# A change to a kernel

A Trainium2 kernel in raw Bass. Each change is traced through the code before it is run; then its result is given, and at the end why.

## The inputs

From the reference program:

~~~python
kernel_name = 'mk_seq_postln_d2_jaxref_r8_f2ff0c'
~~~

The reference program's inputs, by name, type and shape:

~~~text
L0_attn_x: float32 [2, 1024, 128]
L0_attn_Wq: float32 [128, 128]
L0_attn_bq: float32 [128]
L0_attn_Wk: float32 [128, 128]
L0_attn_bk: float32 [128]
L0_attn_Wv: float32 [128, 128]
L0_attn_bv: float32 [128]
L0_attn_Wo: float32 [128, 128]
L0_attn_bo: float32 [128]
L0_ffn_Wr: float32 [128, 8]
L0_ffn_br: float32 [8]
L0_ffn_W1: float32 [8, 128, 256]
L0_ffn_b1: float32 [8, 256]
L0_ffn_W2: float32 [8, 256, 128]
L0_ffn_b2: float32 [8, 128]
L1_attn_q_a: float32 [16, 128, 64]
L1_attn_q_b: float32 [16, 64, 8]
L1_attn_k_a: float32 [16, 128, 64]
L1_attn_k_b: float32 [16, 64, 8]
L1_attn_v_w: float32 [128, 128]
L1_attn_v_b: float32 [128]
L1_attn_o_w: float32 [128, 128]
L1_attn_o_b: float32 [128]
L1_ffn_q_w: float32 [128, 128]
L1_ffn_q_b: float32 [128]
L1_ffn_k_w: float32 [128, 64]
L1_ffn_k_b: float32 [64]
L1_ffn_v_w: float32 [128, 64]
L1_ffn_v_b: float32 [64]
L1_ffn_o_w: float32 [128, 128]
L1_ffn_o_b: float32 [128]
L1_ffn_router_w: float32 [128, 8]
L1_ffn_router_b: float32 [8]
L1_ffn_w1: float32 [8, 128, 256]
L1_ffn_b1: float32 [8, 256]
L1_ffn_w2: float32 [8, 256, 128]
L1_ffn_b2: float32 [8, 128]
~~~

## The kernel

This version passes the check below. Parts that the changes do not touch are left out, as marked.

~~~python
from contextlib import ExitStack
import concourse.bass as bass
from concourse import mybir
ALU = mybir.AluOpType
ACT = mybir.ActivationFunctionType
AX = mybir.AxisListType
F32 = mybir.dt.float32
BF16 = mybir.dt.bfloat16
U32 = mybir.dt.uint32
I32 = mybir.dt.int32
P = 128
B, S, D = 2, 1024, 128
T = B * S
NT = T // P
TB = S // P
H = 16
NH = B * H
E = 8
F = 2 * D
FB = F // P
CH = 512
NCH = T // CH
TPC = CH // P
CB = NCH // B
BY_SEQUENCE = ((0, 1), (2, 3))
# ... lines 26 to 31 stand in the diff
RING = 4
QUERY_ROWS = 61
AHEAD = 2
FOURS = [range(h, h + 4) for h in range(0, H, 4)]
Q = 32
# ... lines 37 to 40 left out
class Attention:
    def __init__(self, layer, head_dim, scale_dim, causal):
# ... lines 43 to 45 left out
        self.rows = PARTS * PARTS * head_dim
# ... lines 47 to 80 left out
class Head:
# ... lines 82 to 102 left out
    def batch_of(self, c):
        return next(k for k, batch in enumerate(self.a.batches) if c in batch)
    def probs_place(self, c):
        return c if self.a.causal else c % 8
HEADS = [Head(g) for g in range(3 * NH)]
RUNS = (range(0, NH), range(NH, 3 * NH))
CHUNKS = [sum(hd.a.chunks for hd in HEADS[:g]) for g in range(3 * NH + 1)]
BATCHES = [sum(len(hd.a.batches) for hd in HEADS[:g]) for g in range(3 * NH + 1)]
GROUP = [sum(hd.ends_group for hd in HEADS[:g]) for g in range(3 * NH + 1)]
GROUPS = [[hd for hd in HEADS if GROUP[hd.g] == i] for i in range(GROUP[-1])]
ADDS = [sum(heads[0].a.adds for heads in GROUPS[:i]) for i in range(len(GROUPS) + 1)]
def pv_before(g, c):
    if not HEADS[g].a.causal and c >= 8:
        return BATCHES[g] + (c - 8) // 4 + 1
    if g == 0:
        return 0
    if HEADS[g - 1].a.causal:
        return BATCHES[g - 1] + HEADS[g - 1].batch_of(c) + 1
    return BATCHES[g - 1] + (c + 8) // 4 + 1
# ... lines 122 to 130 left out
    return (0, g, k) if g < NH else (2, g, k)
def at_unit(f, m, half):
    return (1 + 2 * f, m, half)
def units_places(f):
    return ([at_unit(f, -1, i) for i in range(IN_FRONT)]
# ... lines 136 to 144 stand in the diff
          + units_places(0)
          + [at_head(g, k) for g in RUNS[1] for k in range(len(HEADS[g].a.batches))]
          + units_places(1))
BETWEEN = {place: [] for place in PLACES}
def later(place, by):
    return PLACES[PLACES.index(place) + by]
def put(place, *steps):
    BETWEEN[place].extend(steps)
def put_attention_out(L, b, place, at=range(10)):
    c0, c1 = BY_SEQUENCE[b]
    k = 2 * L + 1
    at = [later(place, i) for i in at]
    put(at[0], ("aT", L, c0))
    put(at[1], ("aT", L, c1))
    if L == 2:
        put(at[2], ("mla", L, c0))
        put(at[3], ("mla", L, c1))
        return at[4]
    put(at[2], ("proj", L, c0))
    put(at[3], ("proj", L, c1), ("stats", k, c0))
    put(at[4], ("stats", k, c1))
    put(at[5], ("root", k, (c0, c1)))
    put(at[6], ("norm", k, c0), ("norm", k, c1))
    put(at[7], ("xT", k, c0))
    put(at[8], ("xT", k, c1))
    return at[9]
def put_routing(f, b, place, at):
    for i, step in zip(at, ("logits", "route_top", "route_exp", "route_weights", "route_gate")):
        put(later(place, i), (step, f, b))
def put_gate_sums(f, b, place, at=range(4)):
# ... lines 175 to 184 stand in the diff
        return later(place, every * n)
    put(at(0), ("qk", i))
    put(at(1), ("qk", i + 1), ("second", i))
    put(at(2), ("v", L, c), ("second", i + 1))
    put(at(3), ("third", i), ("third", i + 1))
# ... lines 190 to 194 left out
def put_stores(L, b, g, at_once, first=0):
    left = [("store", L, b, four, p) for four in range(first, len(FOURS)) for p in range(PARTS)]
    while left:
        n = at_once.pop(0) if at_once else 1
        put(at_head(g, 0), *left[:n])
        left, g = left[n:], g + 1
    return g
def put_norm(k, chunks, place, every=1):
    for c in chunks:
        put(place, ("stats", k, c))
    put(later(place, every), ("root", k, tuple(chunks)))
    for c in chunks:
        put(later(place, 2 * every), ("norm", k, c))
    return later(place, 3 * every)
put_stores(0, 1, put_stores(0, 0, 0, [], first=2), [])
for c, g in enumerate((4, 6, 8, 10)):
    put(at_head(g, 1), ("bias", 0, c))
for w in range(2):
    for quarter in range(4):
# ... lines 214 to 231 stand in the diff
    put_next_qkv(c, later(first, i + 1))
    put(later(first, i + 8), ("bias", 1, c))
put_next_qkv(2, later(first, 40))
put_next_qkv(3, at_head(32, 0))
put(at_head(36, 1), ("bias", 1, 2))
put(at_head(37, 1), ("bias", 1, 3))
put_stores(1, 1, 38, [2, 1])
place = put_attention_out(1, 0, at_head(49, 1))
put_qkv(2, 0, place)
place = put_qkv(2, 1, later(place, 3))
put_stores(2, 0, later(place, 1)[1] + 1, [2, 1])
place = put_attention_out(1, 1, at_head(65, 1), (0, 2, 4, 6, 8, 10, 12, 15, 17, 19))
put_qkv(2, 2, place, 2)
place = put_qkv(2, 3, later(place, 6), 2)
put_stores(2, 1, later(place, 1)[1] + 1, [2, 1])
place = put_attention_out(2, 0, at_head(82, 0), (0, 2, 4, 6, 8))
# ... lines 248 to 255 stand in the diff
put_routing(1, 1, first, (7, 8, 9, 11, 13))
put_gate_sums(1, 1, first, (14, 15, 16, 17))
put_gate_sums(1, 0, first, (18, 19, 20, 21))
for c, i in enumerate((26, 31)):
    put(later(first, 19), ("gather", 1, c))
    put(later(first, i), ("combine", 1, c))
# ... lines 262 to 267 stand in the diff
TAKEN = {step: i + 1 for i, step in enumerate(THROUGH_BANK)}
ROOTS = [step for place in PLACES for step in BETWEEN[place] if step[0] == "root"]
NORMS = [step for place in PLACES for step in BETWEEN[place] if step[0] == "norm"]
ROOT_OF = {(step[1], c): i + 1 for i, step in enumerate(ROOTS) for c in step[2]}
NORM_OF = {step[1:]: i + 1 for i, step in enumerate(NORMS)}
STATS = [step for place in PLACES for step in BETWEEN[place] if step[0] == "stats"]
STATS_OF = {step[1:]: i + 1 for i, step in enumerate(STATS)}
# ... lines 275 to 277 left out
BIAS_OF = {step[1:]: i + 1 for i, step in enumerate(BIASES)}
assert [step[1] for step in THIRDS] == list(range(2 * NCH, 6 * NCH))
def build(nc, inp, out):
    ctx = ExitStack()
    with ctx:
# ... lines 283 to 285 left out
        def sem(name):
            if name not in sems:
                sems[name] = ctx.enter_context(nc.semaphore(name))
            return sems[name]
        qk_dram = [nc.dram_tensor(f"qk_parts_{a.layer}", (B, 2, a.width, PARTS * PARTS, S), BF16, kind="Internal").ap()
                   for a in ATTENTIONS]
        x_blocks = [nc.dram_tensor(f"x_blocks_{f}", (BLOCKS * P, D), F32, kind="Internal").ap() for f in range(2)]
        y_blocks = [nc.dram_tensor(f"y_blocks_{f}", (BLOCKS * P, D), F32, kind="Internal").ap() for f in range(2)]
        x = sb("x", [P, NT, D])
        xT = sb("xT", [P, T])
        x_plus = sb("x_plus", [P, NT, D])
        acc = sb("acc", [P, NT, D])
        parts = [sb("q_parts", [P, PARTS, T], BF16), sb("k_parts", [P, PARTS, T], BF16)]
        rest = sb("rest", [P, 4, CH])
        qk = sb("qk", [P, RING, 2, S], BF16)
        v_all = [sb("v8", [P, NH, TB, 9]), sb("v4", [P, NH, TB, 5])]
        v_heads = [sb("v_head8", [P, RING, TB, Q]), sb("v_head4", [P, RING, TB, Q])]
        probs = sb("probs", [P, 9, CH])
# ... lines 304 to 310 left out
        neg_parts = sb("neg_parts", [P, RING, PARTS, TB], BF16)
        neg_rows = sb("neg_rows", [PARTS * TB, RING, P], BF16)
        den_inv = sb("den_inv", [P, 2, TB, 4])
        a_tok = sb("a_tok", [P, NT, D])
        aT = sb("aT", [P, T])
        hidden = probs[:, 0:4, :].rearrange("p (m f) c -> p m f c", f=FB)
# ... lines 317 to 327 left out
        gateT = aT[0:E, :]
        zeros = sb("zeros", [P, D])
        weighted = sb("weighted", [P, TOP, TB, E])
        chosen = sb("chosen", [P, TB + 1, E], BF16)
        ranks = sb("ranks", [P, TB + 1, E])
        counted = sb("counted", [P, 5, E])
        tables = sb("tables", [P, BLOCKS, E])
        block_at_i = sb("block_at_i", [P, BLOCKS], I32)
        block_at = sb("block_at", [P, BLOCKS])
        expert = sb("expert", [P, BLOCKS])
        expert_i = sb("expert_i", [P, BLOCKS], I32)
        b1_blocks = sb("b1_blocks", [P, FB, BLOCKS])
        places_f = sb("places_f", [P, TOP, TB])
        places = sb("places", [P, TOP * TB], U32)
# ... lines 342 to 349 stand in the diff
        iota = sb("iota", [P, E])
        ident = sb("ident", [P, P])
        ident16 = sb("ident16", [P, P], BF16)
        mask16 = sb("mask16", [P, 4, P], BF16)
        w_sb = {n: sb("sb_" + n, list(ap.shape)) for n, (ap, _) in inp.items()
                if n not in ("x", "q_aT", "k_aT", "k_b")}
        w_sb["q_aT"] = acc[0:RANK]
        w_sb["k_aT"] = acc[RANK:P]
        w_sb["k_b"] = sb("sb_k_b", [P, H, D // H])[RANK:P]
        w_eff = [sb("wq_eff", [P, D]), sb("wk_eff", [P, D])]
        bank = [ctx.enter_context(nc.psum_tensor(f"bank{i}", [P, CH], F32)) for i in range(8)]
# ... lines 361 to 364 left out
        SHARED = bank[7]
        neg_ps = SHARED[0:PARTS * TB, 0:P // 2].bitcast(BF16)
# ... lines 367 to 371 left out
        for n, (ap, g) in inp.items():
# ... lines 373 to 375 left out
        def pieces(n):
            into, of = w_sb[n][:], inp[n][0]
            if len(of.shape) < 3 or of.shape[1] * of.shape[2] <= P:
                return [(into, of)]
            step = of.shape[1] // 4
            return [(into[:, i:i + step], of[:, i:i + step]) for i in range(0, of.shape[1], step)]
        def loaded(eng, g):
            eng.wait_ge(sem(f"loaded_{g}"), 16 * sum(len(pieces(n)) for n in groups[g]))
        def ge(eng, name, value):
            if value > 0:
                eng.wait_ge(sem(name), value)
        def taken(eng, *step):
            eng.wait_ge(sem("taken"), TAKEN[step])
# ... lines 389 to 395 stand in the diff
            if a.layer == 1:
                return w_eff[0][:], w_eff[1][:], w_sb["wvT1"][:], w_sb["bv1"], None, None
            return w_sb["wq2"][:], w_sb["wk2"][:], w_sb["wv2"][:], w_sb["bv2"], w_sb["bq2"], w_sb["bk2"]
        def qk_loaded(hd):
            wide = min(hd.g // RING + 1, 2 * NH // RING)
            return 16 * (2 * wide + hd.g // RING + 1 - wide)
# ... lines 402 to 407 left out
        def at_place_before(run, g, k):
            here = at_head(g, k)
            return None if here == at_head(run.start, 0) else later(here, -1)
        def bcast(ap):
            return ap.unsqueeze(2).to_broadcast([P, TB, E])
# ... lines 413 to 415 left out
        def _(sp):
            def load(g):
                return [(g, into, of) for n in groups[g] for into, of in pieces(n)]
            def load_weight(g, into, of):
                sp.dma_start(into, of).then_inc(sem(f"loaded_{g}"), 16)
            def store_part(L, b, four, p):
                a = ATTENTIONS[L]
                of_heads = slice(a.hd * FOURS[four][0], a.hd * (FOURS[four][-1] + 1))
                for w in range(2):
                    if L == 0 and four == 0 and p == 0:
                        sp.wait_ge(sem("part3"), (2 * b + w + 1) * CB)
                    if L > 0 and four == 0 and p == 0:
                        sp.wait_ge(sem("part3"), item(L, BY_SEQUENCE[b][-1], w) + 1)
                    to = qk_dram[L][b, w, of_heads].rearrange("p (i j) t -> p i j t", j=PARTS)
                    mine = parts[w][of_heads, p, S * b:S * (b + 1)].unsqueeze(1).to_broadcast(
                        [a.hd * len(FOURS[four]), PARTS, S])
                    sp.dma_start(to[:, p, :, :] if w == 0 else to[:, :, p, :], mine
                                 ).then_inc(sem(f"parts_out{b}{four}"), 16)
            def load_head(g):
                hd = HEADS[g]
                a, b, h = hd.a, hd.b, hd.h
                if h % 4 == 0:
                    sp.wait_ge(sem(f"parts_out{b}{h // 4}"), 16 * 2 * PARTS * (a.layer + 1))
                if a.causal:
                    ge(sp, "scores_k", CHUNKS[max(g - RING + 1, 0)])
                elif hd.n < 2 * RING:
                    sp.wait_ge(sem("scores_k"), CHUNKS[2 * NH - RING + hd.place + 1])
                else:
                    sp.wait_ge(sem("scores_k"), CHUNKS[g - 2 * RING + 1])
                each = a.hd // len(hd.data_rows)
                for i, into in enumerate(hd.data_rows):
                    first = a.hd * h + each * i
                    rows = qk_dram[a.layer][b, :, first:first + each].rearrange("w d r t -> (d r) w t")
                    sp.dma_start(qk[into, hd.place], rows).then_inc(sem(f"qk_in{hd.slot}"), 16)
            def load_max(g):
                hd = HEADS[g]
                sp.wait_ge(sem("neg_rows"), g + 1)
                sp.dma_start(qk[hd.max_row:hd.max_row + PARTS, hd.place, 0, :].rearrange("p (t q) -> p t q", q=P),
                             neg_rows[:, hd.slot, :]).then_inc(sem(f"max_in{hd.slot}"), 16)
            def between(place):
                for kind, *which in BETWEEN[place]:
                    if kind == "store":
                        store_part(*which)
            def head(run, g):
# ... lines 460 to 510 stand in the diff
                if c == 0:
                    for piece in load("attn0"):
                        load_weight(*piece)
            sp.wait_ge(sem("constants"), CONSTANTS)
            for row in (QUERY_ROWS, P // 2 + QUERY_ROWS):
                sp.dma_start(qk[row:row + PARTS, :, 1, :], qk[96:96 + PARTS, :, 1, :]).then_inc(sem("ones"), 16)
            sp.wait_ge(sem("ones"), 32)
            for p in range(PARTS):
                store_part(0, 0, 0, p)
            for g in range(AHEAD + 1):
                load_head(g)
            for p in range(PARTS):
                store_part(0, 0, 1, p)
            load_max(0)
# ... lines 525 to 538 stand in the diff
                    store_part(1, 0, four, p)
            for g in RUNS[1][0:AHEAD + 1]:
                load_head(g)
            load_max(RUNS[1].start)
            later_weights = load("attn2") + load("route1") + load("ffn1")
# ... lines 544 to 552 stand in the diff
                sp.dma_start(out.rearrange("(t p) d -> p t d", p=P)[:, tiles(c), :], x[:, tiles(c), :]
                             ).then_inc(sem("stored"), 16)
            sp.wait_ge(sem("stored"), 16 * NCH)
        @block.gpsimd
        def _(pool):
# ... lines 558 to 566 left out
            nc.gpsimd.memset(ident[:], 0.0).then_inc(sem("identity"), 1)
            pool.wait_ge(sem("identity"), 1)
            nc.gpsimd.affine_select(out=ident[:], in_=ident[:], compare_op=ALU.not_equal, fill=1.0, base=0,
# ... lines 570 to 585 left out
            constant(nc.gpsimd.iota(block_at_i[:], pattern=[[P, BLOCKS]], base=0, channel_multiplier=0))
            constant(nc.gpsimd.memset(chosen[:], 0.0))
            constant(nc.gpsimd.memset(zeros[:], 0.0))
# ... lines 589 to 592 left out
            constant(nc.gpsimd.memset(qk[96:96 + PARTS, :, 1, :], 1.0))
# ... lines 594 to 602 left out
            def third(i, L, w, t):
                wd = ATTENTIONS[L].width
                pool.wait_ge(sem("part2"), i + 1)
                nc.gpsimd.tensor_tensor(parts[w][0:wd, 2, t], rest[0:wd, i % 4, :], parts[w][0:wd, 1, t], ALU.subtract
                                        ).then_inc(sem("part3"), 1)
            def between(place):
                for kind, *which in BETWEEN[place]:
                    if kind == "bias":
# ... lines 611 to 614 left out
                        else:
                            loaded(pool, "attn1")
                            pool.wait_ge(sem("normed"), NORM_OF[(2, c)])
                        nc.gpsimd.tensor_tensor(x_plus[:, tiles(c), :], x[:, tiles(c), :],
                                                w_sb[f"bo{L}"][:].unsqueeze(1).to_broadcast([P, TPC, D]), ALU.add
# ... lines 620 to 632 left out
                    if kind == "scatter":
                        scatter(*which)
# ... lines 635 to 637 left out
                s = of_sequence(b)
                pool.wait_ge(sem("route_weights"), B * f + b + 1)
                for i in range(2):
                    link(nc.gpsimd.tensor_tensor(weighted[:, i], pick[:, i, s], bcast(small[:, 1 + i, s]), ALU.mult))
                nc.gpsimd.tensor_tensor(gate[:, s], weighted[:, 0], weighted[:, 1], ALU.add).then_inc(sem("gate"), 1)
# ... lines 643 to 649 stand in the diff
                nc.gpsimd.indirect_dma_start(x_blocks[f], bass.IndirectOffsetOnAxis(ap=places[:, i:i + 1], axis=0),
                                             tokens_of[:, t, :], None).then_inc(sem("scattered"), 16)
            def gather(f, c):
                pool.wait_ge(sem("pv"), BATCHES[RUNS[f].stop])
                for m in range(2):
                    pool.wait_ge(sem(f"y_stored{m}"), 16 * BLOCK_UNITS // 2 * (f + 1))
                for i in (0, 1):
                    for t in range(TPC * c, TPC * (c + 1)):
                        at = TB * i + t
                        nc.gpsimd.indirect_dma_start(
                            yg[:, at, :], None, y_blocks[f],
                            bass.IndirectOffsetOnAxis(ap=places[:, at:at + 1], axis=0)).then_inc(sem(f"gathered{c}"), 16)
            def take_v(g):
                hd = HEADS[g]
                a = hd.a
                ge(pool, "pv", BATCHES[max(g - RING + 1, 0)])
# ... lines 666 to 702 left out
            def mask(g, which):
                c = HEADS[g].a.masked[which]
                p = probs[:, HEADS[g].probs_place(c), :].rearrange("p (t q) -> p t q", q=P)
                pool.wait_ge(sem("probs"), CHUNKS[g] + c + 1)
# ... lines 707 to 738 left out
        def _(act):
# ... lines 740 to 743 left out
            def second(i, L, w, t):
                wd = ATTENTIONS[L].width
                if L == 0:
                    act.wait_ge(sem("rest"), i + 1)
                else:
                    taken(act, "qk", i)
                nc.scalar.activation(parts[w][0:wd, 1, t], rest[0:wd, i % 4, :], ACT.Copy).then_inc(sem("part2"), 1)
# ... lines 751 to 766 left out
            def between(place):
                for step in BETWEEN[place]:
# ... lines 769 to 773 left out
                                             ACT.Copy).then_inc(sem("taken"), 1)
                    if kind == "mla":
                        full(act, step)
                        nc.scalar.activation(xT[:, tokens(which[1])], SHARED[:], ACT.Identity,
                                             bias=w_sb["bo2"][:, 0:1]).then_inc(sem("taken"), 1)
                    if kind == "xT":
                        full(act, step)
                        nc.scalar.activation(xT[:, tokens(which[1])], SHARED[:], ACT.Copy).then_inc(sem("taken"), 1)
# ... lines 782 to 785 left out
                                             ).then_inc(sem("taken"), 1)
# ... lines 787 to 791 left out
                                             ).then_inc(sem("taken"), 1)
# ... lines 793 to 795 left out
                                             ).then_inc(sem("taken"), 1)
# ... lines 797 to 800 left out
                                             ).then_inc(sem("taken"), 1)
# ... lines 802 to 823 left out
            def take_sums(i):
                act.wait_ge(sem("pv"), BATCHES[GROUPS[i][-1].g + 1])
# ... lines 826 to 834 left out
            def head(run, g):
                hd = HEADS[g]
                group_done = g > run.start and HEADS[g - 1].ends_group
                for k, batch in enumerate(hd.a.batches):
                    for c in batch:
# ... lines 840 to 842 left out
                        nc.scalar.activation(probs[:, hd.probs_place(c), :], S2[i % len(S2)][:], ACT.Exp,
                                             scale=hd.a.scale).then_inc(sem("probs"), 1)
# ... lines 845 to 853 left out
            def experts(f, last):
                def hid(m):
                    at = UNITS * f + m
                    act.wait_ge(sem("hid_ps"), at + 1)
                    if m >= 2:
                        act.wait_ge(sem("y_ps"), at - 1)
                    for fb in range(FB):
                        into, ps = hidden[:, m % 2, fb, :], bank[2 * (m % 2) + fb]
                        if m < BLOCK_UNITS:
                            act.wait_ge(sem("b1_blocks"), f + 1)
                            for j in blocks_of(m):
                                of = slice(P * (j % TPC), P * (j % TPC + 1))
# ... lines 866 to 884 left out
            nc.scalar.activation(sums[:, 0, 0:1], ident[:, 0:1], ACT.Copy).then_inc(sem("table"), 1)
# ... lines 886 to 894 left out
        def _(dve):
# ... lines 896 to 918 left out
            def qkv_first():
                for m, (b, w, c) in enumerate(items_first):
                    second_rest(m, 0, w, tokens(CB * b + c), bank[2 + m % 2]).then_inc(sem("rest"), 1)
# ... lines 922 to 949 left out
            def normalise(i):
                first = GROUPS[i][0]
# ... lines 952 to 976 left out
            def layer_sum(k, c):
# ... lines 978 to 981 left out
                else:
                    dve.wait_ge(sem("y_taken"), UNITS * f + BLOCK_UNITS + E * (c - CB + 1))
# ... lines 984 to 998 left out
            def normed(k, c):
                dve.wait_ge(sem("rstd"), ROOT_OF[(k, c)])
                for t in range(TPC * c, TPC * (c + 1)):
                    ins = nc.vector.tensor_scalar(x[:, t, :], x_plus[:, t, :], mean_var[:, t, 0:1], rstd[:, t:t + 1],
                                                  ALU.subtract, ALU.mult)
                ins.then_inc(sem("normed"), 1)
# ... lines 1005 to 1011 left out
            def route_first(f, b):
                s = of_sequence(b)
                nc.vector.tensor_tensor(logits[:, s, :], SHARED[:, 0:TB * E].rearrange("p (t e) -> p t e", e=E),
                                        w_sb[f"br_{f}"][:].unsqueeze(1).to_broadcast([P, TB, E]), ALU.add
                                        ).then_inc(sem("taken"), 1)
# ... lines 1017 to 1028 left out
            def picked(s):
                link(nc.vector.tensor_copy(top_f[:, s, :], top_at[:, s, 0:2]))
                for i in range(2):
                    ins = nc.vector.tensor_tensor(pick[:, i, s], iota[:].unsqueeze(1).to_broadcast([P, TB, E]),
                                                  bcast(top_f[:, s, i]), ALU.is_equal)
                link(ins)
            def route_weights(f, b):
                s = of_sequence(b)
                w1, w2, tmp, inv = (small[:, i, s] for i in (1, 2, 3, 4))
                dve.wait_ge(sem("route_exp"), B * f + b + 1)
                if f == 0:
                    picked(s)
                    link(nc.vector.tensor_scalar(tmp, small[:, 0, s], 1.0, None, ALU.add))
                    link(nc.vector.reciprocal(w1, tmp))
                    link(nc.vector.tensor_tensor(w2, small[:, 0, s], w1, ALU.mult))
                else:
# ... lines 1045 to 1052 left out
                    link(nc.vector.tensor_tensor(w1, top[:, s, 0], inv, ALU.mult))
                    link(nc.vector.tensor_tensor(w2, top[:, s, 1], inv, ALU.mult))
                if b == 0:
                    nc.vector.tensor_tensor(chosen[:, 0:TB, :], pick[:, 0, s], pick[:, 1, s], ALU.add
                                            ).then_inc(sem("route_weights"), 1)
                else:
                    nc.vector.engine_nop().then_inc(sem("route_weights"), 1)
            def take_ranks(step):
                full(dve, step)
# ... lines 1062 to 1069 stand in the diff
                link(nc.vector.reduce_sum(many, per_expert, AX.X))
# ... lines 1071 to 1076 stand in the diff
                link(nc.vector.reduce_sum(expert[:], tables[:], AX.X))
                link(nc.vector.tensor_scalar(expert[:], expert[:], float(E - 1), None, ALU.min))
                nc.vector.tensor_copy(expert_i[:], expert[:]).then_inc(sem("experts_known"), 1)
            def slots(f):
                s = of_sequence(0)
                link(nc.vector.tensor_tensor(ranks[:, 0:TB, :], ranks[:, 0:TB, :],
                                             counted[:, 1, :].unsqueeze(1).to_broadcast([P, TB, E]), ALU.add))
                for i in range(TOP):
                    link(nc.vector.tensor_tensor(tables[:, 0:TB, :], pick[:, i, s], ranks[:, 0:TB, :], ALU.mult))
                    link(nc.vector.reduce_sum(places_f[:, i, :], tables[:, 0:TB, :], AX.X))
                nc.vector.tensor_copy(places[:], places_f[:].rearrange("p i t -> p (i t)")).then_inc(sem("slots"), 1)
            def biases(f):
                loaded(dve, f"ffn{f}")
                of_expert = w_sb[f"b1_{f}"][:].rearrange("p (e f) -> p f e", f=FB)
                for fb in range(FB):
                    link(nc.vector.tensor_tensor(tables[:], expert[:].unsqueeze(2).to_broadcast([P, BLOCKS, E]),
                                                 iota[:].unsqueeze(1).to_broadcast([P, BLOCKS, E]), ALU.is_equal))
                    link(nc.vector.tensor_tensor(tables[:], tables[:],
                                                 of_expert[:, fb, :].unsqueeze(1).to_broadcast([P, BLOCKS, E]), ALU.mult))
                    link(nc.vector.reduce_sum(b1_blocks[:, fb, :], tables[:], AX.X))
                nc.vector.engine_nop().then_inc(sem("b1_blocks"), 1)
            def combine(f, c):
                dve.wait_ge(sem(f"gathered{c}"), 16 * TOP * TPC * (f + 1))
                taken(dve, "gb", f, c)
                for i in range(TOP):
# ... lines 1102 to 1107 left out
            def between(place):
                for step in BETWEEN[place]:
                    kind, *which = step
                    if kind == "proj":
# ... lines 1112 to 1115 left out
                        nc.vector.tensor_tensor(x_plus[:, t, :], SHARED[:].rearrange("p (t d) -> p t d", d=D),
                                                x_plus[:, t, :], ALU.add).then_inc(sem("taken"), 1)
# ... lines 1118 to 1124 left out
                    if kind == "norm":
                        normed(*which)
# ... lines 1127 to 1135 left out
                    if kind == "ranks":
                        take_ranks(step)
                    if kind == "blocks":
                        block_of(*which)
                    if kind == "slots":
                        slots(*which)
# ... lines 1142 to 1145 left out
                    if kind == "gx":
# ... lines 1147 to 1149 left out
                        if m >= 2:
                            dve.wait_ge(sem("hid_ps"), UNITS * f + m - 1)
                        nc.vector.tensor_copy(xgT[m % 2][:, 0:n], SHARED[:, 0:n]).then_inc(sem("taken"), 1)
                    if kind == "v":
# ... lines 1154 to 1156 left out
                        v_out(ATTENTIONS[L], c, SHARED).then_inc(sem("taken"), 1)
            def rests(place):
                for kind, *which in BETWEEN[place]:
                    if kind == "qk":
                        L, c, w = item_of(which[0])
                        second_rest(which[0], L, w, tokens(c), SHARED).then_inc(sem("taken"), 1)
            def experts(f, last):
# ... lines 1164 to 1167 left out
                for m in range(UNITS):
# ... lines 1169 to 1171 left out
                    dve.wait_ge(sem("y_ps"), at + 1)
# ... lines 1173 to 1202 left out
        def _(pe):
# ... lines 1204 to 1237 left out
            def scores_by_query(i):
# ... lines 1239 to 1245 left out
                first = True
                if a.query_diagonal(c):
                    mm(s1[:], ident16[:], mask16[:].rearrange("p t k -> p (t k)"), start=True, stop=False,
                       skip_group_check=True)
                    first = False
# ... lines 1251 to 1275 left out
            def probs_by_v(g, k):
# ... lines 1277 to 1285 left out
                pe.wait_ge(sem("probs"), CHUNKS[g] + a.batches[k][-1] + 1)
# ... lines 1287 to 1297 left out
                ins.then_inc(sem("pv"), 1)
# ... lines 1299 to 1304 left out
            def between(place):
                for step in BETWEEN[place]:
# ... lines 1307 to 1319 left out
                    if kind == "proj":
# ... lines 1321 to 1323 left out
                        for t in range(TPC):
                            tile = TPC * c + t
                            ins = mm(SHARED[:, P * t:P * (t + 1)], aT[:, P * tile:P * (tile + 1)], w_sb[f"woT{L}"][:],
                                     start=True, stop=True)
                    if kind == "mla":
                        L, c = which
                        taken(pe, "aT", L, c)
                        move_in("taken", TAKEN[step])
                        ins = mm(SHARED[:], w_sb["wo2"][:], aT[0:ATTENTIONS[L].width, tokens(c)], start=True, stop=True)
                    if kind == "xT":
                        k, c = which
                        pe.wait_ge(sem("normed"), NORM_OF[(k, c)])
                        move_in("taken", TAKEN[step])
                        for t in range(TPC):
                            ins = nc.tensor.transpose(SHARED[:, P * t:P * (t + 1)], x[:, TPC * c + t, :], ident[:])
                    if kind == "logits":
# ... lines 1340 to 1344 left out
                        for t in range(TB):
                            tile = TB * b + t
                            ins = mm(SHARED[:, E * t:E * (t + 1)], xT[:, P * tile:P * (tile + 1)], w_sb[f"wr_{f}"][:],
                                     start=True, stop=True)
                    if kind == "gateT":
# ... lines 1350 to 1352 left out
                        for t in range(TPC):
                            ins = nc.tensor.transpose(SHARED[0:E, P * t:P * (t + 1)], gate[:, TPC * c + t, :], ident[:])
                    if kind == "gb":
# ... lines 1356 to 1358 left out
                        for t in range(TPC):
                            tile = TPC * c + t
                            ins = mm(SHARED[:, P * t:P * (t + 1)], gateT[:, P * tile:P * (tile + 1)],
                                     w_sb[f"b2_{f}"][:], start=True, stop=True)
                    if kind == "qk":
# ... lines 1364 to 1368 left out
                        ins = mm(SHARED[0:a.width, :], qkv_weights(a)[w], xT[:, tokens(c)], start=True, stop=True)
                    if kind == "v":
                        L, c = which
                        move_in("taken", TAKEN[step])
                        ins = values(ATTENTIONS[L], c, SHARED)
                    if kind == "ranks":
                        pe.wait_ge(sem("route_weights"), B * which[0] + 1)
                        move_in("taken", TAKEN[step])
                        ins = mm(SHARED[:, 0:(TB + 1) * E], earlier16[:], chosen[:].rearrange("p t e -> p (t e)"),
                                 start=True, stop=False, skip_group_check=True)
                        for t in range(TB):
                            ins = mm(SHARED[:, E * (t + 1):E * (TB + 1)].rearrange("p (t e) -> p t e", e=E), ones16[:],
                                     chosen[:, t:t + 1, :].to_broadcast([P, TB - t, E]), start=False, stop=t == TB - 1,
                                     skip_group_check=True)
                    if kind == "mtok":
                        taken(pe, "mla", 2, which[0])
                        move_in("taken", TAKEN[step])
                        for t in range(TPC):
                            tile = TPC * which[0] + t
# ... lines 1388 to 1398 stand in the diff
                        loaded(pe, "low_rank")
                        move_in("taken", TAKEN[step])
                        for h in FOURS[quarter]:
                            ins = mm(SHARED[:, 8 * h:8 * h + 8], w_sb[a_n][:, h, :], w_sb[b_n][:, h, :],
                                     start=True, stop=True)
                    ins.then_inc(sem("shared_full"), 1)
            def head(run, g, asked):
                hd = HEADS[g]
                for k, batch in enumerate(hd.a.batches):
# ... lines 1408 to 1419 left out
                    elif g > run.start:
                        probs_by_v(g - 1, len(HEADS[g - 1].a.batches) - 1)
                    between(at_head(g, k))
                return asked
            def experts(f, last):
                def up(m):
# ... lines 1426 to 1438 stand in the diff
                        if e == 0:
                            taken(pe, *(("xT", 1, c) if f == 0 else ("mla", 2, c)))
                        for fb in range(FB):
                            ins = mm(bank[2 * (m % 2) + fb][:], w_sb[f"w1_{f}"][:, e, P * fb:P * (fb + 1)],
                                     xT[:, tokens(c)], start=True, stop=True)
                    ins.then_inc(sem("hid_ps"), 1)
                def down(m):
# ... lines 1446 to 1457 stand in the diff
                                     start=fb == 0, stop=fb == FB - 1)
                    ins.then_inc(sem("y_ps"), 1)
                loaded(pe, f"ffn{f}")
                pe.wait_ge(sem("max_taken"), CHUNKS[RUNS[f].stop])
                turn_sums(last)
# ... lines 1463 to 1465 left out
                for m in range(UNITS):
                    if m + 1 < UNITS:
# ... lines 1468 to 1474 left out
            for f, run in enumerate(RUNS):
                ge(pe, "y_taken", UNITS * f)
# ... lines 1477 to 1490 left out
def kernel(**inputs):
# ... lines 1492 to 1498 left out
    arrays, inp = {}, {}
    def give(name, a, group):
        a = np.ascontiguousarray(a)
        arrays["in_" + name] = a
        inp[name] = (nc.dram_tensor("in_" + name, a.shape, _mybir.dt.from_np(a.dtype), kind="ExternalInput").ap(), group)
    def over_tokens(row):
        return np.broadcast_to(row.reshape(1, -1), (P, row.size))
    give("x", g["L0_attn_x"].reshape(T, D), "x")
    give("wqT0", g["L0_attn_Wq"].T, "attn0")
    give("wkT0", g["L0_attn_Wk"].T, "attn0")
    give("wvT0", g["L0_attn_Wv"].T, "attn0")
    give("woT0", g["L0_attn_Wo"].T, "attn0")
    give("bq0", g["L0_attn_bq"].reshape(D, 1), "attn0")
    give("bk0", g["L0_attn_bk"].reshape(D, 1), "attn0")
# ... lines 1513 to 1518 left out
    def experts(f, wr, br, w1, b1, w2, b2):
# ... lines 1520 to 1545 left out
~~~

## The check

Each version is built for the chip and then run in the instruction-level simulator with its race detector on. The run must end, and the outputs must be finite and agree with the reference within bounds. A version can fail by a data race, a semaphore race, a deadlock, NaN or inf, wrong values, a read of memory that it has not written, or a refusal by the build. The simulator fills memory that was never written with NaN and refuses most reads of bytes that still belong to an earlier tile.

## Change 1, to the kernel above

~~~diff
--- before.py
+++ after.py
@@ -26,6 +26,7 @@
 TOP = 2
 BLOCKS = (TOP * S + E * (P - 1)) // P
 BLOCK_UNITS = -(-BLOCKS // TPC)
+PRELOADED = 18
 UNITS = BLOCK_UNITS + CB * E
 IN_FRONT = 6
 PARTS = 3
@@ -136,9 +137,6 @@
             + [at_unit(f, m, half) for m in range(UNITS) for half in range(2)])
 def blocks_of(m):
     return range(TPC * m, min(TPC * (m + 1), BLOCKS))
-def blocks_in(f, m):
-    mine = [len(blocks_of(i)) for i in range(m % 2, BLOCK_UNITS, 2)]
-    return f * sum(mine) + sum(mine[:m // 2 + 1])
 def dense_unit(m):
     return CB + (m - BLOCK_UNITS) // E, (m - BLOCK_UNITS) % E
 PLACES = ([at_head(g, k) for g in RUNS[0] for k in range(2)]
@@ -175,10 +173,10 @@
     for i, step in zip(at, [(kind, f, c) for c in BY_SEQUENCE[b] for kind in ("gateT", "gb")]):
         put(later(place, i), step)
 def put_places_of_tokens(f, place, at, each):
-    for i, step in zip(at, ("ranks", "blocks", "slots", "biases")):
+    for i, step in zip(at, ("ranks", "slots", "blocks")):
         put(later(place, i), (step, f))
     for i in range(TOP * TB):
-        put(later(place, at[2] + 1 + i // each), ("scatter", f, i))
+        put(later(place, at[1] + 1 + int(i / each)), ("scatter", f, i))
 def put_qkv(L, c, place, every=1):
     i = item(L, c, 0)
     def at(n):
@@ -214,18 +212,19 @@
         put(at_head(13 + 2 * w + quarter // 2, quarter % 2), ("eff", w, quarter))
 place = put_attention_out(0, 0, at_head(17, 1), (0, 1, 2, 4, 5, 7, 8, 10, 11, 12))
 put_routing(0, 0, place, (0, 1, 3, 4, 5))
-put_places_of_tokens(0, place, (6, 7, 8, 9), 2)
+put_places_of_tokens(0, place, (6, 7, 8), 1.78)
 def put_next_qkv(c, place):
     place = put_norm(2, (c,), place)
     put(place, ("xT", 2, c))
     return put_qkv(1, c, later(place, 1))
 first = at_unit(0, -1, 0)
-put_attention_out(0, 1, first, (0, 1, 2, 3, 4, 5, 6, 7, 9, 10))
-for m, i in enumerate((4, 5, 6, 8, 10, 12)):
+put(first, ("biases", 0))
+put_attention_out(0, 1, first, (0, 1, 3, 5, 6, 7, 8, 9, 11, 12))
+for m, i in enumerate((2, 4, 6, 8, 10, 12)):
     put(later(first, i), ("gx", 0, m))
-put_routing(0, 1, first, (11, 12, 13, 14, 15))
-put_gate_sums(0, 1, first, (16, 17, 19, 20))
-put_gate_sums(0, 0, first, (13, 14, 15, 18))
+put_routing(0, 1, first, (13, 14, 15, 16, 17))
+put_gate_sums(0, 1, first, (18, 19, 28, 29))
+put_gate_sums(0, 0, first, (20, 21, 22, 23))
 for c, i in enumerate((26, 31)):
     put(later(first, 19), ("gather", 0, c))
     put(later(first, i), ("combine", 0, c))
@@ -248,8 +247,9 @@
 put_routing(1, 0, place, (0, 2, 4, 6, 10))
 put(later(place, 1), ("mtok", 0))
 put(later(place, 3), ("mtok", 1))
-put_places_of_tokens(1, place, (12, 14, 16, 20), 1)
+put_places_of_tokens(1, place, (12, 14, 16), 1)
 first = at_unit(1, -1, 0)
+put(first, ("biases", 1))
 for m, i in enumerate((0, 1, 6, 8, 10, 12)):
     put(later(first, i), ("gx", 1, m))
 put_attention_out(2, 1, first, (2, 3, 4, 5, 6))
@@ -262,6 +262,8 @@
     put_norm(4, (c,), later(first, i + 1))
 put_norm(4, (2,), later(first, 38))
 put(PLACES[-1], ("stats", 4, 3), ("root", 4, (3,)), ("norm", 4, 3))
+PRELOADS = ({29 + i: (range(6 * i, 6 * i + 3), range(6 * i + 3, 6 * i + 6)) for i in range(3)},
+            {89 + i: (range(3 * i, 3 * i + 1), range(3 * i + 1, 3 * i + 3)) for i in range(6)})
 THROUGH_BANK = [step for place in PLACES for step in BETWEEN[place]
                 if step[0] in ("aT", "proj", "mla", "xT", "logits", "gateT", "gb", "qk", "v", "eff", "ranks", "mtok",
                                "gx")]
@@ -342,8 +344,8 @@
         earlier16 = sb("earlier16", [P, P], BF16)
         ones16 = sb("ones16", [P, P], BF16)
         before128 = sb("before128", [P, E, E])
-        xg = [parts[0][:, i, S:T].bitcast(F32) for i in range(2)]
-        xgT = [parts[1][:, i, S:T].bitcast(F32) for i in range(2)]
+        xg = [part[:, i, S:T].bitcast(F32) for part in parts for i in range(PARTS)]
+        xgT = [rest[:, i, :] for i in range(2)]
         y_out = sums
         yg = probs[:, 4:8, :].rearrange("p a (t d) -> p (a t) d", d=D)
         iota_i = sb("iota_i", [P, E], I32)
@@ -389,7 +391,12 @@
         def full(eng, step):
             eng.wait_ge(sem("shared_full"), TAKEN[step])
         def block_weights(f):
-            return w_sb[f"w1_{1 - f}"], w_sb[f"w2_{1 - f}"]
+            w1, w2 = w_sb[f"w1_{1 - f}"], w_sb[f"w2_{1 - f}"]
+            at = [(w1[:, e, :], w2[:, e, :, :].rearrange("p f d -> p (f d)")) for e in range(E)]
+            wide = [part[:, i, 0:S].bitcast(F32) for part in parts for i in range(PARTS)]
+            wide += [tile[:, t:t + 4, :].rearrange("p t d -> p (t d)") for tile in (a_tok, x_plus) for t in (0, 4)]
+            wide += [probs[:, 4 + i, :] for i in range(5)]
+            return at + [(tile[:, 0:F], tile[:, F:2 * F]) for tile in wide]
         def qkv_weights(a):
             if a.layer == 0:
                 return w_sb["wqT0"][:], w_sb["wkT0"][:], w_sb["wvT0"][:], w_sb["bv0"], w_sb["bq0"], w_sb["bk0"]
@@ -460,51 +467,51 @@
                 hd = HEADS[g]
                 if g + AHEAD + 1 < run.stop:
                     load_head(g + AHEAD + 1)
+                f = 0 if run is RUNS[0] else 1
+                preloads = PRELOADS[f].get(g, ((), ()))
+                if preloads[0]:
+                    preload(f, preloads[0])
                 if g + 1 < run.stop:
                     load_max(g + 1)
+                if preloads[1]:
+                    preload(f, preloads[1])
                 for k in range(len(hd.a.batches)):
                     between(at_head(g, k))
-            def load_w1(f, m):
-                for j in blocks_of(m):
-                    e = nc.sync.value_load(expert_i[0:1, j:j + 1], min_val=0, max_val=E - 1)
-                    sp.dma_start(block_weights(f)[0][:, TPC * (m % 2) + j % TPC, :],
-                                 inp[f"w1_{f}"][0][:, bass.ds(e, 1), :].rearrange("p a f -> p (a f)")
-                                 ).then_inc(sem(f"w1_in{m % 2}"), 16)
-            def load_w2(f, m):
-                for j in blocks_of(m):
-                    e = nc.sync.value_load(expert_i[0:1, j:j + 1], min_val=0, max_val=E - 1)
-                    sp.dma_start(block_weights(f)[1][:, TPC * (m % 2) + j % TPC, :, :].rearrange("p f d -> p (f d)"),
-                                 inp[f"w2_{f}"][0][:, bass.ds(e, 1), :, :].rearrange("p a f d -> p (a f d)")
-                                 ).then_inc(sem(f"w2_in{m % 2}"), 16)
-            def load_x(f, m):
-                n = len(blocks_of(m))
-                sp.dma_start(xg[m % 2][:, 0:P * n].rearrange("p (j d) -> p j d", d=D),
-                             x_blocks[f].rearrange("(j p) d -> p j d", p=P)[:, TPC * m:TPC * m + n, :]
-                             ).then_inc(sem(f"x_in{m % 2}"), 16)
-            def first_blocks(f):
+            def load_block_weights(f, j):
+                e = nc.sync.value_load(expert_i[0:1, j:j + 1], min_val=0, max_val=E - 1)
+                w1, w2 = block_weights(f)[j]
+                sp.dma_start(w1, inp[f"w1_{f}"][0][:, bass.ds(e, 1), :].rearrange("p a f -> p (a f)")
+                             ).then_inc(sem(f"w_in{j // TPC}"), 16)
+                sp.dma_start(w2, inp[f"w2_{f}"][0][:, bass.ds(e, 1), :, :].rearrange("p a f d -> p (a f d)")
+                             ).then_inc(sem(f"w_in{j // TPC}"), 16)
+            def preload(f, blocks):
                 sp.wait_ge(sem("experts_known"), f + 1)
                 ge(sp, "y_ps", UNITS * f)
-                for m in range(2):
-                    load_w1(f, m)
-                for m in range(2):
-                    load_w2(f, m)
+                taken(sp, "aT", 2 * f, 1)
+                if f == 0:
+                    sp.wait_ge(sem("normed"), NORM_OF[(1, 1)])
+                elif blocks[-1] >= PRELOADED - 2:
+                    sp.wait_ge(sem("scattered"), 16 * TOP * TB * (f + 1))
+                for j in blocks:
+                    load_block_weights(f, j)
+            def blocks(f):
                 sp.wait_ge(sem("scattered"), 16 * TOP * TB * (f + 1))
-                for m in range(2):
-                    load_x(f, m)
-            def blocks(f):
                 for m in range(BLOCK_UNITS):
                     n = len(blocks_of(m))
-                    if m + 2 < BLOCK_UNITS:
-                        taken(sp, "gx", f, m)
-                        load_x(f, m + 2)
-                        sp.wait_ge(sem("hid_ps"), UNITS * f + m + 1)
-                        load_w1(f, m + 2)
-                        sp.wait_ge(sem("y_ps"), UNITS * f + m + 1)
-                        load_w2(f, m + 2)
+                    sp.dma_start(xg[m][:, 0:P * n].rearrange("p (j d) -> p j d", d=D),
+                                 x_blocks[f].rearrange("(j p) d -> p j d", p=P)[:, TPC * m:TPC * m + n, :]
+                                 ).then_inc(sem(f"x_in{m}"), 16)
+                sp.wait_ge(sem("pv"), BATCHES[RUNS[f].stop])
+                for j in range(PRELOADED, BLOCKS):
+                    load_block_weights(f, j)
+                for m in range(BLOCK_UNITS):
+                    n = len(blocks_of(m))
                     sp.wait_ge(sem("y_taken"), UNITS * f + m + 1)
                     sp.dma_start(y_blocks[f].rearrange("(j p) d -> p j d", p=P)[:, TPC * m:TPC * m + n, :],
                                  y_out[:, m % 2, 0:P * n].rearrange("p (j d) -> p j d", d=D)
                                  ).then_inc(sem(f"y_stored{m % 2}"), 16)
+            def clear(f, j):
+                sp.dma_start(x_blocks[f][P * j:P * (j + 1), :], zeros[:]).then_inc(sem("cleared"), 16)
             for c in range(NCH):
                 sp.dma_start(x[:, tiles(c), :], inp["x"][0].rearrange("(t p) d -> p t d", p=P)[:, tiles(c), :]
                              ).then_inc(sem(f"loaded_x{c}"), 16)
@@ -525,14 +532,12 @@
             first_weights = load("low_rank") + load("route0") + load("ffn0") + load("attn1")
             for g in RUNS[0]:
                 head(RUNS[0], g)
-                if g in (2, 4):
-                    sp.dma_start(x_blocks[g // 2 - 1].rearrange("(j p) d -> p j d", p=P),
-                                 zeros[:].unsqueeze(1).to_broadcast([P, BLOCKS, D])).then_inc(sem("cleared"), 16)
+                if g < BLOCKS:
+                    clear(0, g)
                 if 0 < g <= len(first_weights):
                     load_weight(*first_weights[g - 1])
             for piece in first_weights[RUNS[0].stop - 1:]:
                 load_weight(*piece)
-            first_blocks(0)
             blocks(0)
             for four in range(len(FOURS)):
                 for p in range(PARTS):
@@ -544,9 +549,10 @@
             for g in RUNS[1]:
                 head(RUNS[1], g)
                 at = g - RUNS[1].start - 6
+                if 0 <= g - RUNS[1].start < BLOCKS:
+                    clear(1, g - RUNS[1].start)
                 if 0 <= at < len(later_weights):
                     load_weight(*later_weights[at])
-            first_blocks(1)
             blocks(1)
             for c in range(NCH):
                 sp.wait_ge(sem("normed"), NORM_OF[(4, c)])
@@ -643,7 +649,7 @@
             def scatter(f, i):
                 t = i % TB
                 pool.wait_ge(sem("slots"), f + 1)
-                pool.wait_ge(sem("cleared"), 32)
+                pool.wait_ge(sem("cleared"), 16 * BLOCKS * (f + 1))
                 if f == 1:
                     taken(pool, "mtok", t // TPC)
                 tokens_of = (x, x_plus)[f]
@@ -1062,8 +1068,7 @@
                 nc.vector.tensor_copy(ranks[:], SHARED[:, 0:(TB + 1) * E].rearrange("p (t e) -> p t e", e=E)
                                       ).then_inc(sem("taken"), 1)
                 taken(dve, *step)
-            def block_of(f):
-                many, start, end = (counted[:, i, :] for i in range(3))
+                many, start = counted[:, 0, :], counted[:, 1, :]
                 per_expert = tables[:, 0:E, :]
                 link(nc.vector.tensor_tensor(per_expert, ranks[:, TB, :].unsqueeze(2).to_broadcast([P, E, E]),
                                              block_at[:, 0:E].unsqueeze(1).to_broadcast([P, E, E]), ALU.is_gt))
@@ -1071,6 +1076,8 @@
                 link(nc.vector.tensor_tensor(per_expert, before128[:], many.unsqueeze(1).to_broadcast([P, E, E]),
                                              ALU.mult))
                 link(nc.vector.reduce_sum(start, per_expert, AX.X))
+            def block_of(f):
+                many, start, end = (counted[:, i, :] for i in range(3))
                 link(nc.vector.scalar_tensor_tensor(end, many, float(P), start, ALU.mult, ALU.add))
                 link(nc.vector.tensor_tensor(tables[:], block_at[:].unsqueeze(2).to_broadcast([P, BLOCKS, E]),
                                              end.unsqueeze(1).to_broadcast([P, BLOCKS, E]), ALU.is_ge))
@@ -1388,11 +1395,11 @@
                             ins = nc.tensor.transpose(SHARED[:, P * t:P * (t + 1)], xT[:, P * tile:P * (tile + 1)], ident[:])
                     if kind == "gx":
                         f, m = which
-                        pe.wait_ge(sem(f"x_in{m % 2}"), 16 * (BLOCK_UNITS // 2 * f + m // 2 + 1))
+                        pe.wait_ge(sem(f"x_in{m}"), 16 * (f + 1))
                         move_in("taken", TAKEN[step])
                         for j in blocks_of(m):
                             at = P * (j % TPC)
-                            ins = nc.tensor.transpose(SHARED[:, at:at + P], xg[m % 2][:, at:at + P], ident[:])
+                            ins = nc.tensor.transpose(SHARED[:, at:at + P], xg[m][:, at:at + P], ident[:])
                     if kind == "eff":
                         w, quarter = which
                         a_n, b_n = (("q_aT", "q_b"), ("k_aT", "k_b"))[w]
@@ -1426,13 +1433,12 @@
                     ge(pe, "hid", FB * (UNITS * f + m - 1))
                     if m < BLOCK_UNITS:
                         taken(pe, "gx", f, m)
-                        pe.wait_ge(sem(f"w1_in{m % 2}"), 16 * blocks_in(f, m))
-                        w1 = block_weights(f)[0]
+                        pe.wait_ge(sem(f"w_in{m}"), 32 * len(blocks_of(m)) * (f + 1))
                         for fb in range(FB):
                             for j in blocks_of(m):
                                 of = slice(P * (j % TPC), P * (j % TPC + 1))
                                 ins = mm(bank[2 * (m % 2) + fb][:, of],
-                                         w1[:, TPC * (m % 2) + j % TPC, P * fb:P * (fb + 1)], xgT[m % 2][:, of],
+                                         block_weights(f)[j][0][:, P * fb:P * (fb + 1)], xgT[m % 2][:, of],
                                          start=True, stop=True)
                     else:
                         c, e = dense_unit(m)
@@ -1446,12 +1452,10 @@
                     at = UNITS * f + m
                     ge(pe, "y_taken", at - 1)
                     pe.wait_ge(sem("hid"), FB * (at + 1))
-                    if m < BLOCK_UNITS:
-                        pe.wait_ge(sem(f"w2_in{m % 2}"), 16 * blocks_in(f, m))
                     for t in range(TPC if m >= BLOCK_UNITS else len(blocks_of(m))):
                         for fb in range(FB):
                             if m < BLOCK_UNITS:
-                                w2 = block_weights(f)[1][:, TPC * (m % 2) + t, fb, :]
+                                w2 = block_weights(f)[TPC * m + t][1][:, D * fb:D * (fb + 1)]
                             else:
                                 w2 = w_sb[f"w2_{f}"][:, dense_unit(m)[1], fb, :]
                             ins = mm(Y[m % 2][:, P * t:P * (t + 1)], hidden[:, m % 2, fb, P * t:P * (t + 1)], w2,
~~~

### Trace

1. The diff, hunk by hunk.
- `PRELOADED = 18`; `blocks_in` removed.
- `put_places_of_tokens`: order ranks, slots, blocks; biases taken out; scatters follow slots.
- Unit-phase places for f = 0 move; `("biases", f)` goes to `first`; scatter and preload places change for f = 1.
- `PRELOADS`: SP heads 29 to 31 and 89 to 94.
- `xg` becomes six views of `parts[..., S:T]`; `xgT` moves to `rest[:, 0:2]`.
- `block_weights` gives one place per block.
- SP: `preload`, a new `blocks`, `clear`; semaphores `w_in{m}`, `x_in{m}`, `cleared`.
- Pool: the `cleared` threshold. DVE: `many` and `start` move into `take_ranks`.
- PE: waits and weight operands of `gx`, `up`, `down`.

2. Constants. `BLOCKS` = (2048 + 8·127)//128 = 23, `BLOCK_UNITS` = 6, `UNITS` = 22. Places in `block_weights` number 8 + 6 + 4 + 5 = 23, so j = 22 lands on `probs[:, 8, :]`, the ninth row. A wide place needs 2F = 512 fp32; `parts[:, i, 0:S]` is 1024 bf16 = 512 fp32, four tiles of `a_tok` are 512, and a `probs` row is 512. `w2` at `[D*fb:D*(fb+1)]` matches the flattened (f d). No new SBUF tensor appears.

3. Semaphore totals. Unit 0 gets 4 blocks × 32 = 128 and PE waits 128·(f+1); unit 5 has three blocks and waits 96·(f+1). Could f = 1 increments satisfy an f = 0 wait? `ge(sp, "y_ps", UNITS * f)` puts them after every f = 0 unit. `x_in{m}` gets one DMA per f. The Trainium skill says only the full sum proves that several DMAs landed, and each wait is for the full sum. `down` lost its wait, but its w2 counts in the `w_in` wait that `up(m)` made earlier on PE.

4. `cleared`: f = 0 has 23 DMAs at g = 0..22, total 368; f = 1 brings it to 736. Can clears of f = 1 meet the 368 wait? SP issues them after `blocks(0)`, which waits for all f = 0 scatters. Each clear is [128, 128] from `zeros`, covered by the constants wait on SP.

5. DVE order. `take_ranks` copies `ranks`, waits on its own `taken`, then links `many` and `start`. `slots` reads `counted[:, 1, :]`, already written, and of `ranks` alters only `ranks[:, 0:TB]`; of what `take_ranks` made, `block_of` then needs only `counted`. `tables` is reused after linked reductions. `biases` reads `expert` after `block_of`, and ACT waits for `b1_blocks` before using it. No value is read before it is made.

6. Schedule ends. For f = 0, `place` is (17,1) + 12, index 47 of 64. Blocks fall at 55, head 27, k = 1; the last scatter at 47 + 8 + int(15/1.78) = 63, the last place of the run. For f = 1, with four batches per layer-2 head (as `pv_before` counts), `place` is (84,0), blocks fall at (88,0), and the last scatter at (91,2). SP waits on `experts_known` at 29 and 89, having already issued `load_max(29)` and `load_max(89)`. PE's exact lead is in left-out lines; the printed places show no need for max 30 or 90 before the blocks step.

7. Destinations of the preload, f = 0. `w1_1` and `w2_1` are loaded from DRAM only in run 1, after SP has waited on `y_taken` for all six units. `parts[..., 0:S]`: were the layer-0 stores still reading? `load_head` on SP waited for every `parts_out0*` at 96, so they had finished. `a_tok[0:8]`: `taken(sp, "aT", 0, 1)` follows PE's transposes of chunks 0 and 1. `x_plus[0:8]`: `normed` for (1,1) follows its reads; sequence 1's projection touches tiles 8 to 15.

8. f = 1. `w1_0` and `w2_0` are guarded by `y_ps` at 22. `parts` for sequence 0 was stored before heads 64 to 79 loaded. `x_plus[0:8]` is the scatter source there: does a weight overwrite it early? Only blocks 16 and 17 use it, and `blocks[-1] >= 16` waits for scattered = 512 first. Could `x_plus` also be the residual? Only chunks 0 and 1 get `mtok` in the printed steps, so it cannot serve as the residual of all four; nothing printed reads it after the scatter.

9. `probs[:, 4..8]`. Loads 18 to 22 follow `pv` at the run's total, so PE has read every probability. `hidden` is rows 0 to 3. `yg` overlays rows 4 to 7: Pool's gather waits `y_stored` for three units of each parity, and each store follows `y_taken`, hence PE's reads of units 0 to 5. That alias closes.

10. `xgT` in `rest` and `xg` in `parts[S:T]`. Pool's `third` read of `rest` precedes `part3`, the stores, the head loads and the scores, so DVE's `gx` copy is ordered after it. Layer-1 `qk` begins near `first` + 31, unit 12, when DVE has passed `y_ps` of the block units. `xgT[m % 2]` reuse waits `hid_ps` at `UNITS * f + m - 1`, which is `up(m - 2)`.

11. Later writers of the borrowed places. The `qk` copies, `second` and `third` into `parts`, bias and layer sum into `x_plus`, and `normalise` into `a_tok` all come after units 0 to 5 through DVE's `y_ps` waits.

12. Unit places, f = 0. `gx` is at 2, 4, 6, 8, 10, 12; units 2 to 5 are unchanged and 0 and 1 earlier. xT is at 9 and 11, logits at 13, gate at 17, gateT of chunk 2 at 18, gb at 19 = (6,1). Dense unit 6 is the first on chunk 2: is `acc` ready when DVE takes it? That part of DVE's `experts` is left out; `combine` does wait for `taken(dve, "gb", ...)`. If unit 6 waits so too, PE and ACT reach (6,1) without needing DVE's unit 6, so no cycle arises. Chunk 3's gb at 29 precedes unit 14 (place 34). Chunks 0 and 1 get gb at 21 and 23, before combines at 26 and 31.

13. Could PE hang at `gx` 0 at place 2? x loads are issued by SP after the scatters at (31,1) and before SP's `pv` wait, so nothing in the chain needs PE past that point. Root at 7 waits on DVE stats at 5 and 6, norm at 8 on root; the places ascend.

14. Weighing. No fault shows on the printed lines. The riskiest new access is the weights of blocks 16 and 17 over `x_plus` in f = 1, closed by `sp.wait_ge(sem("scattered"), 16 * TOP * TB * (f + 1))`; the alias of `probs` with `yg` is closed by the `y_stored` wait. The remaining doubt is the left-out wait of dense unit 6 on gb, which would be a race. The forecast is a pass.

Verdict before the run: it passes the check (chance of passing: 79 in 100).

### Result

The version passed the check. It also gave the right result on a Trainium2 chip.

## Why change 1 passed

A near version read memory that it had not written, or went out of bounds:

~~~text
RuntimeError: Attempt to read data for sbuf tensor counted (id: 46) accessed memory that's uninitialized
~~~

From that version to this one:

~~~diff
--- before.py
+++ after.py
@@ -1069,6 +1069,5 @@
                                       ).then_inc(sem("taken"), 1)
                 taken(dve, *step)
-            def block_of(f):
-                many, start, end = (counted[:, i, :] for i in range(3))
+                many, start = counted[:, 0, :], counted[:, 1, :]
                 per_expert = tables[:, 0:E, :]
                 link(nc.vector.tensor_tensor(per_expert, ranks[:, TB, :].unsqueeze(2).to_broadcast([P, E, E]),
@@ -1078,4 +1077,6 @@
                                              ALU.mult))
                 link(nc.vector.reduce_sum(start, per_expert, AX.X))
+            def block_of(f):
+                many, start, end = (counted[:, i, :] for i in range(3))
                 link(nc.vector.scalar_tensor_tensor(end, many, float(P), start, ALU.mult, ALU.add))
                 link(nc.vector.tensor_tensor(tables[:], block_at[:].unsqueeze(2).to_broadcast([P, BLOCKS, E]),
~~~

The change moves `"slots"` ahead of `"blocks"` in `put_places_of_tokens`. `slots` adds `counted[:, 1, :]`, the experts' start rows, to `ranks`. Formerly those rows were computed in `block_of`, which ran first.

The move is safe because the computation moved too. In this version `take_ranks` takes `many, start = counted[:, 0, :], counted[:, 1, :]` and runs both reductions, ending with `link(nc.vector.reduce_sum(start, per_expert, AX.X))`. Only then comes `slots`, and after it `block_of`, which needs `counted` only for `end`.

The near version differs exactly there: `def block_of(f):` still stands before the two reductions. With the new order, `slots` for f = 0 then reads `counted[:, 1, :]` before any instruction has written it. The message names that tensor: "sbuf tensor counted (id: 46) accessed memory that's uninitialized". It does not name the reading instruction; the add in `slots` is the only printed read of `counted` that the differing lines leave ahead of its write.

The rule comes from the message and the code: the check refuses most reads of memory not yet written, here DVE's read of `counted`, and DVE follows the order in which the places issue its steps. The run shows no fault in the larger rewiring of weights and `xg`.

The trace in hindsight. The forecast was right. Step 5 decided it: it placed `many` and `start` in `take_ranks`, before `slots` reads `counted[:, 1, :]`, which is the fault of the near version. Step 14 ranked the weights over `x_plus` as riskiest instead, so the place that actually broke nearby was closed but not singled out.

One clause of step 8 is too strong: "nothing printed reads it after the scatter" overlooks `normed`, which reads `x_plus[:, t, :]` for the printed `put_norm(4, ...)` steps of chunks 0 and 1. Those reads are safe only if the layer sum has rewritten the tiles first, as step 11 assumes; its lines are left out. Recounted: 23 blocks, 23 places, `cleared` 368 and 736, scattered 512, last scatters at index 63 and (91,2).

Step 6 rested on left-out lines for PE's lead, and step 12 for the wait of dense unit 6 on gb; step 8 inferred the residual from `mtok`. The pass settles those doubts for the simulator, and the given right result on a chip agrees.

To carry over. When a change reorders scheduled steps that share scratch, list what each step reads and check that its writer still runs earlier in the new order, here `counted[:, 1, :]` for `slots`.
